# Gated recurrence and ternary-weight feed-forward block with layer norms and residuals

A Trainium2 kernel in raw Bass for eight cores, and a series of changes to it. Each change is traced through the code, then its result is given.

Each row tile is normalized from DVE statistics, POOL powers and an ACT Identity activation, then transposed by an SP DMA into `xnT`; PE multiplies it with the bf16 weights in `wt`, ACT applies Sigmoid and Tanh, and DVE runs `tensor_tensor_scan`. The recurrence is transposed back on PE, and the result goes to `x1_d`. Meanwhile the feed-forward weights are reduced to ternary FP8 values in slabs, and two later phases multiply with them, partly through seven-product block schemes. The phases lay different buffers over the same SBUF bytes. Ordering between engines is explicit: `Line` keeps one instruction list per engine, `do` adds 1 to the engine's semaphore, `dma` adds 16 to a slot's semaphore, and the marks that they return are what later instructions wait for.

## The inputs

The reference program's inputs, by name, type and shape, before any split over the cores:

~~~text
L0_attn_x: float32 [16, 2048, 2048]
L0_attn_W: float32 [4096, 2048]
L0_attn_b: float32 [4096]
L0_ffn_w_fc: float32 [5120, 2048]
L0_ffn_w_proj: float32 [2048, 5120]
~~~

## The kernel

This version passes the check below. Parts that the changes do not touch are left out, as marked.

~~~python
import contextlib
import numpy as np
import concourse.bass as bass
import concourse.mybir as mybir
from concourse.bass_utils import run_bass_kernel_spmd
F32 = mybir.dt.float32
BF16 = mybir.dt.bfloat16
FP8 = mybir.dt.float8e4
AF = mybir.ActivationFunctionType
ALU = mybir.AluOpType
AX = mybir.AxisListType
T, C, D, H = 4096, 2048, 4096, 5120
SEQ = 2048
EPS = 1e-5
P = 128
KC = C // P
NP = C // P
CHA = 256
NA = T // CHA
TA = CHA // P
CHF = 512
NF = T // CHF
TF = CHF // P
HT = H // P
NCB = C // 512
HG = 2
NW = 5
NST = 4
NPC = 5
HH = HT // 2
NS = 14
NZ = 7
QDT = FP8
class Line:
    def __init__(self, sem):
        self.sem, self.n, self.todo, self.seen = sem, 0, [], {}
    def wait(self, *marks):
        for m in marks:
            if m is None:
                continue
            if isinstance(m, list):
                self.wait(*m)
                continue
            sem, v = m
            if self.seen.get(sem.name, 0) >= v:
                continue
            self.seen[sem.name] = v
            self.todo.append(lambda e, sem=sem, v=v: e.wait_ge(sem, v))
    def do(self, f, *marks):
        self.wait(*marks)
        self.n += 1
        sem = self.sem
        self.todo.append(lambda e: f(e).then_inc(sem, 1))
        return (sem, self.n)
    def quiet(self, f, *marks):
        self.wait(*marks)
        self.todo.append(f)
    def dma(self, slot, f, *marks):
        self.wait(*marks)
        slot.n += 16
        sem, n = slot.sem, slot.n
        self.todo.append(lambda e: f(e).then_inc(sem, 16))
        return (sem, n)
    def play(self, e):
        for f in self.todo:
            f(e)
class Slot:
    def __init__(self, sem):
        self.sem, self.n = sem, 0
class op:
    @staticmethod
    def activation(*a, **k):
        return lambda e: e.activation(*a, **k)
    @staticmethod
    def bn_aggr(*a, **k):
        return lambda e: e.bn_aggr(*a, **k)
    @staticmethod
    def bn_stats(*a, **k):
        return lambda e: e.bn_stats(*a, **k)
    @staticmethod
    def copy(*a, **k):
        return lambda e: e.copy(*a, **k)
    @staticmethod
    def dma_start(*a, **k):
        return lambda e: e.dma_start(*a, **k)
    @staticmethod
    def matmul(*a, **k):
        return lambda e: e.matmul(*a, **k)
    @staticmethod
    def memset(*a, **k):
        return lambda e: e.memset(*a, **k)
    @staticmethod
    def scalar_tensor_tensor(*a, **k):
        return lambda e: e.scalar_tensor_tensor(*a, **k)
    @staticmethod
    def tensor_copy(*a, **k):
        return lambda e: e.tensor_copy(*a, **k)
    @staticmethod
    def tensor_reduce(*a, **k):
        return lambda e: e.tensor_reduce(*a, **k)
    @staticmethod
    def tensor_scalar(*a, **k):
        return lambda e: e.tensor_scalar(*a, **k)
    @staticmethod
    def tensor_tensor(*a, **k):
        return lambda e: e.tensor_tensor(*a, **k)
    @staticmethod
    def tensor_tensor_scan(*a, **k):
        return lambda e: e.tensor_tensor_scan(*a, **k)
    @staticmethod
    def transpose(*a, **k):
        return lambda e: e.transpose(*a, **k)
def build_program():
    nc = bass.Bass("TRN2", target_bir_lowering=False)
    x_d = nc.dram_tensor("x", [T // P, P, C], F32, kind="ExternalInput").ap()
    w_d = nc.dram_tensor("W", [NP, 2, 2, P, 8 * P], F32, kind="ExternalInput").ap()
    bT_d = nc.dram_tensor("bT", [P, D // P], F32, kind="ExternalInput").ap()
    wfc_d = nc.dram_tensor("wfc", [HT, 2, P, 8 * P], F32, kind="ExternalInput").ap()
    wpj_d = nc.dram_tensor("wpj", [2, HH, 2, P, 2 * 512], F32, kind="ExternalInput").ap()
    id32_d = nc.dram_tensor("id32", [P, P], F32, kind="ExternalInput").ap()
    out_d = nc.dram_tensor("out", [T // P, P, C], F32, kind="ExternalOutput").ap()
    x1_d = nc.dram_tensor("x1_s", [T // P, P, C], F32).ap()
    qfc_d = nc.dram_tensor("qfc_s", [HT, P, KC * P], QDT).ap()
    xh_d = nc.dram_tensor("xh_s", [T // P, P, C], BF16).ap()
    w7_d = nc.dram_tensor("w7_s", [7, P, 2, HH, 512], QDT).ap()
    h_d = nc.dram_tensor("h_s", [T // P, P, HT * P], BF16).ap()
    est = contextlib.ExitStack()
    sem = lambda n: est.enter_context(nc.semaphore(n))
    slots = lambda n, k: [Slot(sem(f"{n}{i}")) for i in range(k)]
    with est:
        PE, DVE, ACT, POOL, SP = (Line(sem("s_" + n)) for n in ("pe", "dve", "act", "pool", "sp"))
        def sb(stack, n, s, d):
            return stack.enter_context(nc.sbuf_tensor(n, s, d))
# ... lines 134 to 136 left out
        def columns(name, names, w):
            t = sb(est, name, [P, w * len(names)], F32)
            return {n: t[:, w * i:w * i + w] for i, n in enumerate(names)}
# ... lines 140 to 144 left out
        sm = columns("sm", ("mv1", "mv2", "mv3", "mv4"), 2)
        s1 = columns("s1", ("ve1", "rs1", "nm1", "ve2", "rs2", "ve3", "rs3", "nm3", "ve4", "rs4", "sc4", "bs4"), 1)
        nm2 = sb(est, "nm2", [P, T // P], F32)
        cm = contextlib.ExitStack()
        xin = sb(cm, "xin", [P, C], F32)
        xn = sb(cm, "xn", [P, C], BF16)
        slab = [sb(cm, f"slab{i}", [P, 1024], F32) for i in range(3)]
        xr = sb(cm, "xr", [P, C], F32)
        qst = [sb(cm, f"qst{i}", [P, 1024], QDT) for i in range(3)]
        xn3 = sb(cm, "xn3", [P, C], BF16)
        cm.close()
        cp = contextlib.ExitStack()
        xb = [sb(cp, f"xb{i}", [P, C // 2], F32) for i in range(2)]
        y = [sb(cp, f"y{i}", [P, C], F32) for i in range(2)]
        hs1 = sb(cp, "hs1", [P, HH, P], BF16)
        pc_b = [sb(cp, f"pc{i}", [P, HH, P], BF16) for i in range(3, NPC)]
        cp.close()
        cw = contextlib.ExitStack()
        sb(cw, "gap0", [P, 12 * 1024], FP8)
        xr2 = sb(cw, "xr2", [P, C], F32)
        sb(cw, "gap1", [P, 12 * 1024], FP8)
        NX = 4
        hTx = sb(cw, "hTx", [P, NX, CHA], F32)
        cw.close()
        cf = contextlib.ExitStack()
        wx1 = sb(cf, "wx1", [P, 4, 3, 1024], QDT)
        sb(cf, "gap2", [P, 12 * 1024], FP8)
        hst_b = [sb(cf, f"hst_b{i}", [P, TF, HG, P], BF16) for i in range(NST)]
        wx2 = sb(cf, "wx2", [P, 1, 3, 1024], QDT)
        cf.close()
        sb(est, "below", [P, 39 * 1024], FP8)
        psA = [est.enter_context(nc.psum_tensor(f"psA{i}", [P, 512], F32)) for i in range(4)]
        psB = est.enter_context(nc.psum_tensor("psB", [P, 2048], F32))
        bankA = [t[:, :] for t in psA]
        bankB = [psB[:, i * 512:(i + 1) * 512] for i in range(4)]
        ra = contextlib.ExitStack()
        wt = sb(ra, "wt", [P, NP, 2, KC * P], BF16)
        xnT = [sb(ra, f"xnT{i}", [P, KC, CHA], BF16) for i in range(2)]
        gt = [sb(ra, f"gt{i}", [P, CHA], F32) for i in range(2)]
        NHT = 21
        hTr = sb(ra, "hTr", [P, NHT, CHA], F32)
        ra.close()
        rs = contextlib.ExitStack()
        sb(rs, "gap5", [P, 146 * 1024], FP8)
        xs = sb(rs, "xs", [P, C], F32)
        rs.close()
        rf = contextlib.ExitStack()
        xn1T0 = sb(rf, "xn1T0", [P, KC, CHF], BF16)
        zb = [sb(rf, f"zb{i}", [P, CHF], F32) for i in range(NZ)]
        wq = sb(rf, "wq", [P, HT, KC * P], QDT)
        xn1T1 = sb(rf, "xn1T1", [P, KC, CHF], BF16)
        q4 = [sb(rf, f"q4_{i}", [P, 4, 512], QDT) for i in range(2)]
        q5 = [sb(rf, f"q5_{i}", [P, 5, 512], QDT) for i in range(2)]
        tx = sb(rf, "tx", [P, KC // 2, CHF // 2], BF16)
        wx0 = sb(rf, "wx0", [P, 9, 3, 1024], QDT)
        rf.close()
        xn1T = [xn1T0, xn1T1]
        wx = [t[:, g] for t, n in ((wx0, 9), (wx1, 4), (wx2, 1)) for g in range(n)]
        rh = contextlib.ExitStack()
        sb(rh, "gap3", [P, 126 * 1024], FP8)
        hst_a = [sb(rh, f"hst_a{i}", [P, TF, HG, P], BF16) for i in range(NST)]
        rh.close()
        rp = contextlib.ExitStack()
        pc = [sb(rp, f"pc{i}", [P, HH, P], BF16) for i in range(3)] + pc_b
        hs0 = sb(rp, "hs0", [P, HH, P], BF16)
        w7 = {}
        w7_half = lambda m, c: w7.__setitem__((m, c), sb(rp, f"w7_{m}{c}", [P, HH, 512], QDT))
        w7_half(6, 1)
        for m in (3, 4, 1, 2):
            w7_half(m, 0)
            w7_half(m, 1)
        w7_half(6, 0)
        sb(rp, "gap4", [P, 6 * 1024], FP8)
        for m in (5, 7):
            w7_half(m, 0)
            w7_half(m, 1)
        rp.close()
        hsum = [hs0, hs1]
        d_c = slots("d_c", 1)[0]
        d_xh = slots("d_xh", 1)[0]
        d_w = slots("d_slab", NW)
        d_xin = slots("d_xin", 1)[0]
        d_tr = slots("d_tr", 2)
        d_xr = slots("d_xr", 2)
        d_xb = slots("d_xb", 2)
        d_st = slots("d_st", 2)
        d_q7 = slots("d_q7", 2)
        d_q = slots("d_q", 3)
        d_wq = slots("d_wq", 10)
        d_wp = slots("d_wp", 7)
        d_hs = slots("d_hs", NST)
        d_pc = slots("d_pc", NPC)
        SP.dma(d_c, op.dma_start(out=bT[:, :], in_=bT_d[:, :]))
        t_const = SP.dma(d_c, op.dma_start(out=id32[:, :], in_=id32_d[:, :]))
        t_half = DVE.do(op.memset(mhalf[:, :], -0.5))
        ring = {"at": 0, "of": 4}
        bank_free = {("A", i): None for i in range(4)} | {("B", i): None for i in range(4)}
        wt_read = {}
        x1_mark = {}
        def next_bank():
            n = ring["at"] % ring["of"]
            ring["at"] += 1
            return ("AB"[n // 4], n % 4), (bankA + bankB)[n]
        xnT_mark = {k: [] for k in range(NA)}
        xnT_free = [None, None]
        xn1T_mark = {q: [] for q in range(NF)}
        xn1T_free = [None, None]
        free = {"xin": None, "xn": None, "nm1": None, "rs1": None, "rs2": None,
                "xn3": None, "nm3": None, "mv1": None, "mv3": None, "xr": None, "rs4": None, "sc4": None, "bs4": None}
        def scaling(n, st, src, t_in):
            mv, ve, rs, nm = sm[f"mv{n}"], s1[f"ve{n}"], s1[f"rs{n}"], s1[f"nm{n}"]
            for j in range(4):
                t = DVE.do(op.bn_stats(st[:, 6 * j:6 * j + 6], src[:, 512 * j:512 * j + 512]), t_in)
            t = DVE.do(op.bn_aggr(mv, st[:, :]), t, free[f"mv{n}"])
            DVE.do(op.tensor_scalar(out=ve, in0=mv[:, 1:2], scalar1=EPS, scalar2=None, op0=ALU.add), t)
            t = DVE.do(op.tensor_scalar(out=mv[:, 0:1], in0=mv[:, 0:1], scalar1=-1.0, scalar2=None, op0=ALU.mult), t)
            t = POOL.do(op.tensor_tensor(out=rs, in0=ve, in1=mhalf[:, :], op=ALU.pow), t, t_half, free[f"nm{n}"])
            t = POOL.do(op.tensor_tensor(out=nm, in0=mv[:, 0:1], in1=rs, op=ALU.mult), t)
            free[f"mv{n}"] = t
            return t
        def ln_stats(src, t_in):
            return scaling(1, st1, src, t_in)
        def ln_norm(src, t, out=None):
            free["nm1"] = t = ACT.do(op.activation(
                out=(xn if out is None else out)[:, :], in_=src[:, :], func=AF.Identity,
                bias=s1["nm1"], scale=s1["rs1"]), t, free["xn"] if out is None else None)
            return t
        def ln_transpose(n, t, src=None):
            k, tt = divmod(n, TA)
            t = SP.dma(d_tr[k % 2] if src is None else d_xb[1], op.dma_start(
                out=xnT[k % 2][:, :, tt * P:(tt + 1) * P], in_=(xn if src is None else src)[:, :], transpose=True),
                t, xnT_free[k % 2])
            if src is None:
                free["xn"] = t
            xnT_mark[k].append(t)
            return t
        def ln_load(n):
            return SP.dma(d_xin, op.dma_start(out=xin[:, :], in_=x_d[n]), free["xin"])
        def rows():
            t_in = ln_load(TA)
            yield
            for n in range(TA, T // P):
                t = ln_stats(xin, t_in)
                yield
                t = ln_norm(xin, t)
                free["xin"] = t
                yield
                if n + 1 < T // P:
                    t_in = ln_load(n + 1)
                yield
                ln_transpose(n, t)
                yield
        xh_mark = {}
        def x3_load(q, tiles=range(TF)):
            for tt in tiles:
                n = q * TF + tt
                xn1T_mark[q].append(SP.dma(d_tr[q % 2], op.dma_start(
                    out=xn1T[q % 2][:, :, tt * P:(tt + 1) * P], in_=xh_d[n], transpose=True),
                    xh_mark[n], xn1T_free[q % 2]))
        qfc_mark = {}
        stage = [s[:, :] for s in slab] + [xr[:, 0:1024], xr[:, 1024:2048]]
        slab_free = [None] * NW
        q_free = [None] * 3
        nslab = [0]
        def slab_load(src, n=3):
            i = nslab[0] % n
            nslab[0] += 1
            t = SP.dma(d_w[i], op.dma_start(out=stage[i], in_=src), slab_free[i])
            return i, t
        acc_free, acc_end = [None], [None]
        phase = [""]
        half = [False]
        def abs_pass(srcs):
            phase[0] = "abs"
            ahead = []
            for n in range(len(srcs)):
                while len(ahead) < min(3, len(srcs) - n):
                    ahead.append(slab_load(srcs[n + len(ahead)]))
                i, t = ahead.pop(0)
                acc_end[0] = slab_free[i] = ACT.do(op.activation(out=stage[i], in_=stage[i], func=AF.Abs,
                                                    accum_out=acc[:, n:n + 1]), t, acc_free[0])
                yield
        def tern_pass(srcs, thr, dst, marks):
            phase[0] = "tern"
            ahead = []
            def lower(n, i, t):
                return ACT.do(op.activation(out=qst[n % 3][:, :], in_=stage[i], func=AF.Sign, scale=1.0 - 2.0 ** -24,
                                            bias=thr, saturate=False), t, q_free[n % 3])
            def store(n, t):
                q_free[n % 3] = marks[n] = SP.dma(d_q[n % 3], op.dma_start(out=dst(n), in_=qst[n % 3][:, :]), t)
            done = None
            for n in range(len(srcs)):
                while len(ahead) < min(3, len(srcs) - n):
                    ahead.append(slab_load(srcs[n + len(ahead)]))
                i, t = ahead.pop(0)
                k = n % 3
                t = lower(n, i, t)
                if done is not None:
                    store(n - 1, done)
                half[0] = True
                yield
                half[0] = False
                slab_free[i] = done = DVE.do(op.scalar_tensor_tensor(
                    out=qst[k][:, :], in0=stage[i], scalar=thr, in1=qst[k][:, :],
                    op0=ALU.is_gt, op1=ALU.min, saturate=False), t)
                yield
            store(len(srcs) - 1, done)
        def mean_abs(n, am, thr, nthr):
            t = DVE.do(op.tensor_reduce(out=amc["red"][:, :], in_=acc[:, 0:n], axis=AX.X, op=ALU.add),
                       acc_end[0])
            acc_free[0] = t
            ones = stage[0][:, 0:P]
            t = DVE.do(op.memset(ones, 1.0), slab_free[0])
            yield
            yield
            yield
            key, bank = next_bank()
            slab_free[0] = t = PE.do(op.matmul(bank[:, 0:1], ones, amc["red"][:, :], start=True, stop=True),
                                     t, bank_free[key])
            yield
            t = DVE.do(op.tensor_scalar(out=amc[am][:, :], in0=bank[:, 0:1], scalar1=1.0 / (H * C),
                                        scalar2=EPS, op0=ALU.mult, op1=ALU.max), t)
            bank_free[key] = t
            t = DVE.do(op.tensor_scalar(out=amc[thr][:, :], in0=amc[am][:, :], scalar1=0.7,
                                        scalar2=None, op0=ALU.mult), t)
            t = DVE.do(op.tensor_scalar(out=amc[nthr][:, :], in0=amc[thr][:, :], scalar1=-1.0,
                                        scalar2=None, op0=ALU.mult), t)
            DVE.wait(t)
            ACT.wait(t)
        def prep_fc():
            fcs = [wfc_d[ht, k] for ht in range(HT) for k in range(2)]
            yield from abs_pass(fcs)
            yield from mean_abs(80, "am_fc", "thr_fc", "nthr_fc")
            yield from tern_pass(fcs, amc["thr_fc"][:, :],
                                 lambda n: qfc_d[n // 2][:, (n % 2) * 1024:(n % 2 + 1) * 1024], qfc_mark)
        q7_free = [[], []]
        q7_done = []
        def prep_pj(start):
# ... lines 383 to 391 left out
            def q4_half(n):
                return q4[(n // 2) % 2][:, 2 * (n % 2):2 * (n % 2) + 2, :].rearrange("p a n -> p (a n)")
            def lower(n, i, t):
                return ACT.do(op.activation(out=q4_half(n), in_=stage[i], func=AF.Sign, scale=1.0 - 2.0 ** -24,
                                            bias=amc["thr_pj"][:, :], saturate=False), t, *q7_free[(n // 2) % 2])
            def store(u, t):
                k, c, g = u % 2, u // HH, u % HH
                SP.dma(d_q7[k], op.dma_start(out=w7_d[0:2, :, c, g, :].rearrange("a p n -> p a n"),
                                             in_=q4[k][:, 0::3, :]), t)
                q7_free[k] = [SP.dma(d_q7[k], op.dma_start(
                    out=w7_d[2:7, :, c, g, :].rearrange("a p n -> p a n"), in_=q5[k][:, :, :]), t)]
            done = low = None
            for n in range(len(pjs)):
                if done is not None:
                    store(n // 2 - 1, done)
                    done = None
# ... lines 408 to 410 left out
                k, h = (n // 2) % 2, n % 2
                dst = q4_half(n)
                if low is None:
                    low = lower(n, i, t)
                t = DVE.do(op.scalar_tensor_tensor(
                    out=dst, in0=stage[i], scalar=amc["thr_pj"][:, :], in1=dst,
                    op0=ALU.is_gt, op1=ALU.min, saturate=False), low)
                slab_free[i] = t
                half[0] = True
                yield
                half[0] = False
# ... lines 422 to 428 left out
                if ahead:
                    low = lower(n + 1, *ahead[0])
                yield
            store(2 * HH - 1, done)
# ... lines 433 to 435 left out
        w_ahead = []
        def w_prefetch(n, depth):
            while len(w_ahead) < min(depth, len(w_todo) - n):
                a = w_todo[n + len(w_ahead)]
                w_ahead.append(slab_load(w_d[a[0], a[1], a[2]], NW))
        def w_load():
            for n, (j, r, k) in enumerate(w_todo):
                w_prefetch(n, NW)
                i, t = w_ahead.pop(0)
                dst = wt[:, j, r, k * 1024:(k + 1) * 1024]
                if r == 0:
                    t = DVE.do(op.tensor_copy(out=dst, in_=stage[i]), t)
                else:
                    t = ACT.do(op.copy(out=dst, in_=stage[i]), t)
                slab_free[i] = t
                w_mark[j, r, k] = t
                if k == 1:
                    yield
        hT_mark = {}
        hT_free = [None] * (NHT + NX)
        gt_free = [None, None]
        gt_at, ngt = {}, [0]
        def hid(k, j):
            n = k * NP + j
            return NHT + n if n < NX else (n - NX) % NHT
        def hT(k, j, a, b):
            i = hid(k, j)
            return hTr[:, i, a:b] if i < NHT else hTx[:, i - NHT, a:b]
        def gemm1(k, j):
            key, bank = next_bank()
            PE.wait(bank_free[key], *xnT_mark[k])
            for role in range(2):
                if k == 0:
                    PE.wait(w_mark[j, role, 0], w_mark[j, role, 1])
                for ct in range(KC):
                    f = op.matmul(
                        bank[:, role * CHA:(role + 1) * CHA], wt[:, j, role, ct * P:(ct + 1) * P],
                        xnT[k % 2][:, ct, :], start=(ct == 0), stop=(ct == KC - 1))
                    if role == 1 and ct == KC - 1:
                        t = PE.do(f)
                    else:
                        PE.quiet(f)
            wt_read[j] = t
            if j == NP - 1:
                xnT_free[k % 2] = t
            return key, bank, t
        def scan(k, j, key, bank, t):
            n, i = ngt[0] % 2, hid(k, j)
            ngt[0] += 1
            if k % (SEQ // CHA) == 0:
                init, t0 = 0.0, None
            else:
                init, t0 = hT(k - 1, j, CHA - 1, CHA), hT_mark[k - 1, j]
            ACT.do(op.activation(out=gt[n][:, :], in_=bank[:, 0:CHA], func=AF.Sigmoid,
                                 bias=bT[:, j:j + 1]), t, t_const, gt_free[n])
            t = ACT.do(op.activation(out=hT(k, j, 0, CHA), in_=bank[:, CHA:2 * CHA], func=AF.Tanh,
                                     bias=bT[:, NP + j:NP + j + 1]), hT_free[i])
            bank_free[key] = t
            t = DVE.do(op.tensor_tensor_scan(
                out=hT(k, j, 0, CHA), data0=gt[n][:, :], data1=hT(k, j, 0, CHA), initial=init,
                op0=ALU.mult, op1=ALU.add), t, t0)
            gt_free[n] = t
            hT_mark[k, j] = t
        t_trans = {}
        def trans(k, tt, pairs):
            for j in pairs:
                i = hid(k, j)
                PE.wait(hT_mark[k, j], *(bank_free["B", b] for b in range(4)), t_const)
                t = PE.do(op.transpose(
                    psB[:, j * P:(j + 1) * P], hT(k, j, tt * P, (tt + 1) * P), id32[:, :]))
                t_trans[k, tt] = t
                if tt == TA - 1:
                    hT_free[i] = t
        class Back:
            def __init__(self, k):
                self.k, self.t, self.buf, self.t_x = k, {}, {}, {}
            def x(self, tt):
                row = self.k * TA + tt
                other = self.k == 0 and tt == 1
                self.buf[tt] = xr2 if other else xr
                before = slab_free[0:2] if other else [free["xr"], slab_free[3], slab_free[4]]
                self.t_x[tt] = POOL.dma(d_xr[other], op.dma_start(out=self.buf[tt][:, :], in_=x_d[row]), *before)
            def s(self, tt):
                for j in range(4):
                    tb = DVE.do(op.bn_stats(st2[:, 6 * j:6 * j + 6], psB[:, 512 * j:512 * j + 512]),
                                t_trans[self.k, tt])
                t = DVE.do(op.bn_aggr(sm["mv2"][:, :], st2[:, :]), tb)
                t = DVE.do(op.tensor_scalar(out=s1["ve2"][:, :], in0=sm["mv2"][:, 1:2], scalar1=EPS,
                                            scalar2=None, op0=ALU.add), t)
                self.t[tt] = POOL.do(op.tensor_tensor(out=s1["rs2"][:, :], in0=s1["ve2"][:, :], in1=mhalf[:, :],
                                                      op=ALU.pow), t, t_half, free["rs2"])
            def t_(self, tt):
                buf = self.buf[tt]
                row = self.k * TA + tt
# ... lines 530 to 538 left out
                x1_mark[row] = POOL.dma(d_st[buf is xr2], op.dma_start(out=x1_d[row], in_=buf[:, :]), t)
            def s3(self, tt):
                self.t[tt] = scaling(3, st2, self.buf[tt], self.t[tt])
            def n3(self, tt):
                row, buf = self.k * TA + tt, self.buf[tt]
                t = ACT.do(op.activation(out=xn3[:, :], in_=buf[:, :], func=AF.Identity,
# ... lines 545 to 559 left out
        def wq_load(g):
            wq_mark[g] = SP.dma(
                d_wq[g], op.dma_start(out=wq[:, 4 * g:4 * g + 4, :], in_=qfc_d[4 * g:4 * g + 4].rearrange("a p c -> p a c")),
                wt_read[4 + g], *(qfc_mark[8 * g + m] for m in range(8)))
        def z_next():
            i = nz[0] % NZ
            nz[0] += 1
            return i
        def hst_next():
            i = nhst[0] % NST
            nhst[0] += 1
            return i
        def hst_of(q, i):
            return (hst_b if q else hst_a)[i]
        def h_store(q, i, ht, t):
            m = POOL.dma(d_hs[i], op.dma_start(
                out=h_d[q * TF:(q + 1) * TF, :, ht * P:(ht + HG) * P].rearrange("a p c -> p a c"),
                in_=hst_of(q, i)[:, :, :, :].rearrange("p a s b -> p a (s b)")), t)
            hst_free[i] = [m]
            h_mark[q].append(m)
# ... lines 580 to 605 left out
        def wq_of(g, r, c):
            return wq[:, g + HH * (r - 1), (c - 1) * K2 * P:c * K2 * P]
        def wx_make(g, *marks):
            DVE.wait(wq_mark[g // 4], wq_mark[(g + HH) // 4], *marks)
            for n, (a, b) in enumerate((((1, 1), (2, 2)), ((1, 1), (1, 2)), ((2, 1), (2, 2)))):
                t = DVE.do(op.tensor_tensor(out=wx[g][:, n, :], in0=wq_of(g, *a), in1=wq_of(g, *b), op=ALU.add,
                                            saturate=False))
            wx_mark[g] = t
        def wx_place(g):
            DVE.do(op.tensor_tensor(out=wq_of(g, 1, 2), in0=wq_of(g, 1, 2), in1=wq_of(g, 2, 2), op=ALU.subtract,
                                    saturate=False), wx_mark[g], fc_read[g + HH])
            wx_mark[g] = DVE.do(op.tensor_tensor(out=wq_of(g, 2, 1), in0=wq_of(g, 1, 1), in1=wq_of(g, 2, 1),
                                                 op=ALU.subtract, saturate=False))
        def w_operand(g, m, ct):
            c = slice(ct * P, (ct + 1) * P)
            if m in (1, 5, 2):
                return wx[g][:, {1: 0, 5: 1, 2: 2}[m], c]
            return wq_of(g, *{3: (1, 1), 4: (2, 2), 7: (1, 2), 6: (2, 1)}[m])[:, c]
        def b_of(x, r, c):
            return x[:, (r - 1) * K2:r * K2, (c - 1) * T2:c * T2]
        t_mark = {}
        def t_make(q):
            x, o = xn1T[q % 2], xn1T[(q + 1) % 2]
            at["t"] = {3: b_of(o, 1, 1), 1: b_of(o, 1, 2), 7: b_of(o, 2, 1), 4: b_of(o, 2, 2), 6: tx[:, :, :],
                       5: b_of(x, 2, 2), 2: b_of(x, 1, 1)}
            DVE.wait(fc_read[HT - 1], st_end[0], *xn1T_mark[q])
            for m, a, b, o in ((3, (1, 2), (2, 2), ALU.subtract), (1, (1, 1), (2, 2), ALU.add),
                               (7, (2, 1), (2, 2), ALU.add), (4, (2, 1), (1, 1), ALU.subtract),
                               (6, (1, 1), (1, 2), ALU.add)):
                t_mark[q, m] = DVE.do(op.tensor_tensor(out=at["t"][m], in0=b_of(x, *a), in1=b_of(x, *b), op=o))
        def seven(q, g):
# ... lines 637 to 639 left out
            def put(r, c, bank, t):
                zi[r, c] = z = z_next()
                zm[r, c] = ACT.do(op.copy(out=zb[z][:, :], in_=bank), t, z_free[z])
                return zm[r, c]
            def add(r, c, bank, t, how="add"):
                z = zb[zi[r, c]][:, :]
                a, b, o = {"add": (z, bank, ALU.add), "sub": (z, bank, ALU.subtract), "rsub": (bank, z, ALU.subtract)}[how]
                zm[r, c] = DVE.do(op.tensor_tensor(out=z, in0=a, in1=b, op=o), t, zm[r, c])
                return zm[r, c]
# ... lines 649 to 659 left out
            for m in (5, 2, 3, 1, 7, 4, 6):
                key, bank = next_bank()
                PE.wait(bank_free[key], t_mark.get((q, m)), wx_mark[g], wx_mark[g + 1])
                for s in range(2):
                    for ct in range(K2):
# ... lines 665 to 695 left out
        NPR = T // P // 2
# ... lines 697 to 703 left out
        st4_free = [None, None]
        def w7_load(m, *marks):
            for c in range(2):
                w7_mark[m] = SP.dma(d_wp[m - 1], op.dma_start(out=w7[m, c][:, :, :], in_=w7_d[W7_AT[m]][:, c]),
                                    *marks, *q7_done)
        def a_load(p, r, c):
            i, marks = pc_free.pop(0)
            t = 2 * p + r - 1
            a_at[p, r, c] = i
            a_mark[p, r, c] = SP.dma(d_pc[i], op.dma_start(
                out=pc[i][:, :, :], in_=h_d[t][:, (c - 1) * HH * P:c * HH * P].rearrange("p (a b) -> p a b", a=HH)),
                *marks, *h_mark[t // TF])
        def a_of(p, rc):
            return pc[a_at[p, rc // 10, rc % 10]]
        def a_sum(p, m, a, b, o):
            i = nsum[0] % 2
            nsum[0] += 1
            t = DVE.do(op.tensor_tensor(out=hsum[i][:, :, :], in0=a_of(p, a)[:, :, :], in1=a_of(p, b)[:, :, :], op=o),
                       a_mark[p, a // 10, a % 10], a_mark[p, b // 10, b % 10], *s_free[i])
            s_mark[p, m] = (i, t)
            return t
        def product(p, m, use):
# ... lines 726 to 734 left out
            for c in range(2):
                key, bank = next_bank()
                PE.wait(bank_free[key])
                for ht in range(HH):
                    f = op.matmul(bank, lhs[:, ht, :], w7[m, c][:, ht, :], start=(ht == 0), stop=(ht == HH - 1))
                    if ht == HH - 1:
                        t = PE.do(f)
                    else:
                        PE.quiet(f)
                bank_free[key] = use(c, bank, t)
# ... lines 745 to 748 left out
        def y_at(r, h, c):
            return y[r - 1][:, ((h - 1) * 2 + c) * 512:((h - 1) * 2 + c + 1) * 512]
        def y_set(r, h, c, bank, t):
            y_mark[r, h, c] = ACT.do(op.copy(out=y_at(r, h, c), in_=bank), t, *y_free[r - 1])
            return y_mark[r, h, c]
# ... lines 754 to 762 left out
        def use3(c, bank, t):
            y_set(1, 2, c, bank, t)
            return y_set(2, 2, c, bank, t)
        def use1(c, bank, t):
            m = y_set(1, 1, c, bank, t)
            DVE.wait(m)
            return y_add(2, 2, c, bank, t)
        def use5(c, bank, t):
            y_add(1, 2, c, bank, t, last=True)
            return y_add(1, 1, c, bank, t, "sub")
        def use7(c, bank, t):
            return y_add(1, 1, c, bank, t)
        def use4(c, bank, t):
            m = y_set(2, 1, c, bank, t)
            DVE.wait(m)
            return y_add(1, 1, c, bank, t, "sub", last=True)
        def use2(c, bank, t):
            y_add(2, 1, c, bank, t, "rsub", last=True)
            return y_add(2, 2, c, bank, t, "sub")
        def use6(c, bank, t):
            return y_add(2, 2, c, bank, t, last=True)
        def xb_load(t):
            for i in range(2):
                k = nxb[0] % 2
                nxb[0] += 1
                xb_mark[t, i] = SP.dma(d_xb[k], op.dma_start(out=xb[k][:, :], in_=x1_d[t][:, i * 1024:(i + 1) * 1024]),
                                       xb_free[k], x1_mark[t])
        def ln4(t, r, pieces):
            m = DVE.do(op.bn_aggr(sm["mv4"][:, :], st4[r - 1][:, :]), *(y_mark[r, h, c] for h in (1, 2) for c in (0, 1)),
                       free["bs4"])
            st4_free[r - 1] = m
            m = DVE.do(op.tensor_scalar(out=s1["ve4"][:, :], in0=sm["mv4"][:, 1:2],
                                        scalar1=amc["amsq_pj"][:, :], scalar2=EPS,
                                        op0=ALU.mult, op1=ALU.add), m)
            m = POOL.do(op.tensor_tensor(out=s1["rs4"][:, :], in0=s1["ve4"][:, :], in1=mhalf[:, :],
                                         op=ALU.pow), m, t_half, free["rs4"])
            m = DVE.do(op.tensor_scalar(out=s1["sc4"][:, :], in0=s1["rs4"][:, :],
                                        scalar1=amc["am_pj"][:, :], scalar2=None, op0=ALU.mult), m, free["sc4"])
            free["rs4"] = m
            mb = DVE.do(op.scalar_tensor_tensor(
                out=s1["bs4"][:, :], in0=sm["mv4"][:, 0:1], scalar=-1.0, in1=s1["sc4"][:, :],
                op0=ALU.mult, op1=ALU.mult), m, free["bs4"])
            mb = DVE.do(op.tensor_tensor(out=s1["bs4"][:, :], in0=s1["bs4"][:, :], in1=nm2[:, t:t + 1], op=ALU.add), mb)
            w = 1024 // pieces
            for i in range(2):
                x = xb[i]
                for j in range(pieces):
                    c = slice(j * w, (j + 1) * w)
                    cy = slice(i * 1024 + j * w, i * 1024 + (j + 1) * w)
                    m = ACT.do(op.activation(out=x[:, c], in_=x[:, c], func=AF.Identity,
                                             bias=s1["bs4"][:, :]), mb, xb_mark[t, i])
                    free["bs4"] = m
                    m = DVE.do(op.scalar_tensor_tensor(
                        out=x[:, c], in0=y[r - 1][:, cy], scalar=s1["sc4"][:, :], in1=x[:, c],
                        op0=ALU.mult, op1=ALU.add), m)
                    free["sc4"] = m
                    xb_free[i] = POOL.dma(d_st[i], op.dma_start(out=out_d[t][:, cy], in_=x[:, c]), m)
            y_free[r - 1] = [m]
        def pair(p):
# ... lines 822 to 838 left out
            m4 = product(p, 4, use4)
            pc_free.append((a_at[p, 2, 2], [m4, t2]))
            ln4(2 * p, 1, 1)
            if nxt:
                a_load(p + 1, 1, 2)
                a_load(p + 1, 2, 1)
            product(p, 2, use2)
            xb_load(2 * p + 1)
            if nxt:
                a_sum(p + 1, 1, 11, 22, ALU.add)
            product(p, 6, use6)
            ln4(2 * p + 1, 2, 1 if nxt else 2)
        def step(g, n=1):
            for _ in range(n):
                if g is None or next(g, "end") == "end":
                    return
        def drain(g):
            for _ in g:
                pass
        PREP = prep_fc()
        owed = [0.0]
        def prep_steps(g, rate):
            owed[0] += rate
            while owed[0] >= 1.0:
                owed[0] -= 1.0
                step(g)
        t_a = SP.dma(d_xin, op.dma_start(out=xin[:, :], in_=x_d[0]))
        t_b = SP.dma(d_xb[0], op.dma_start(out=xs[:, :], in_=x_d[1]))
        w_prefetch(0, NW)
        wl = w_load()
        t_a = ln_stats(xin, t_a)
        step(wl, 1)
        free["xin"] = t_a = ln_norm(xin, t_a)
        t_b = ln_stats(xs, t_b)
        ln_transpose(0, t_a)
        t_b = ln_norm(xs, t_b, xn3)
        hT_free[0:8] = [t_b] * 8
        step(wl, 1)
        hT_free[NHT + 3] = ln_transpose(1, t_b, xn3)
        step(wl, 1)
        ROWS = rows()
        step(ROWS)
        BACK = {3: "s0", 4: "t0", 5: "q0", 7: "s1 n0", 8: "x1", 11: "t1", 12: "q1", 14: "n1"}
        def back_do(back, parts):
            for p in parts.split():
                part = {"x": back.x, "s": back.s, "t": back.t_, "q": back.s3, "n": back.n3}[p[0]]
                part(int(p[1]))
        def back_slot(back, j):
            if j < 3:
                trans(back.k, 0, [12 + j])
            back_do(back, BACK.get(j, ""))
        def back_late(back, j):
            if j == 2:
                trans(back.k, 0, [15])
            if j == 5:
                trans(back.k, 1, range(NP))
        AHEAD = 9
        for j in range(NP):
            step(wl, 2 if j else 1)
            if j >= 13:
                trans(0, 0, range(11) if j == 13 else [j - 3])
            scan(0, j, *gemm1(0, j))
            if j >= NP - AHEAD:
                scan(1, j - (NP - AHEAD), *gemm1(1, j - (NP - AHEAD)))
            step(ROWS, {0: 2, 1: 2, 2: 2, 3: 2, 12: 1, 13: 1, 14: 1}.get(j, 0))
        back = Back(0)
        late = []
        for j in range(AHEAD, NP):
            n = j - AHEAD
            step(ROWS, {0: 2, 2: 2, 3: 1}.get(n, 0))
            if n == 0:
                trans(0, 0, [13, 14, 15])
            back_do(back, {0: "x0 x1", 1: "s0", 2: "t0", 3: "q0", 4: "s1 n0", 5: "t1", 6: "q1"}.get(n, ""))
            late.append((j, gemm1(1, j)))
            if n == 2:
                trans(0, 1, range(NP))
                free["xn3"] = t_trans[0, 1]
            if n >= 2:
                for m, g in late:
                    scan(1, m, *g)
                late = []
        q_free = [t_trans[0, 1]] * 3
        for k in range(2, NA):
            last = k == NA - 1
            for j in range(NP):
                if k == 2 and j == 0:
                    first, back = back, Back(1)
                    back_do(first, "n1")
                    back_do(back, "x0")
                    trans(1, 0, range(12))
                back_slot(back, j)
                if j >= 13:
# ... lines 931 to 935 left out
                elif j in (0, 2, 3, 4, 8, 10, 11, 12):
                    step(ROWS)
                twice = phase[0] == "tern" and j in (6, 9)
                if phase[0] != "tern":
                    step(PREP, (k, j) > (2, 0))
                elif j in (1, 2, 6, 9, 10, 13, 14, 15):
                    step(PREP)
                if last and j in (11, 13):
                    wq_load((j - 11) // 2)
# ... lines 945 to 947 left out
                if half[0]:
                    step(PREP)
                if twice:
                    step(PREP, 2)
            back = Back(k)
            back_do(back, "x0")
# ... lines 954 to 956 left out
        def prep_two(rate):
            prep_steps(PREP2, rate)
            if half[0]:
                step(PREP2)
        for ht in range(HT):
            if ht < NP:
                back_slot(back, ht)
                if ht == NP - 1:
                    a_end = (PE.sem, PE.n), (DVE.sem, DVE.n), (ACT.sem, ACT.n), *q_free
            if ht in (15, 21, 27, 33):
                x3_load(1, [(ht - 15) // 6])
# ... lines 968 to 976 left out
        q7_free[0] = q7_free[1] = [m for f in hst_free for m in f]
        hst_free = [[free["xr"]] + f for f in hst_free]
        ring["of"], ring["at"] = 8, 0
        plain = list(range(NS, HH)) + list(range(HH + NS, HT))
        FIRST = 2
        for q in range(1, NF):
# ... lines 983 to 991 left out
            for g in range(0, NS, 2):
                for n, _ in enumerate(seven(q, g)):
                    if not last and n < 6:
                        prep_two(0.34 if phase[0] == "abs" else 0.28)
            xn1T_free[(q + 1) % 2] = st_end[0]
            if last:
# ... lines 998 to 1004 left out
            for n, ht in enumerate(plain[FIRST:]):
                if not last:
                    if n == 0:
                        x3_load(q + 1)
                    if n < 8:
                        prep_two(1.6 if phase[0] == "abs" else 0.97)
                elif n == 6:
                    w7_load(4, fc_read[HH - 1])
# ... lines 1013 to 1021 left out
        xb_free = [st_end[0], st_end[0]]
        y_free = [[st_end[0], *slab_free[:3]], [st_end[0], *slab_free[:3]]]
        a_sum(0, 1, 11, 22, ALU.add)
        for p in range(NPR):
            pair(p)
        for s in d_st:
            SP.wait((s.sem, s.n))
            POOL.wait((s.sem, s.n))
        with nc.Block() as block:
            @block.sync
            def _(e):
                SP.play(e)
            @block.tensor
            def _(e):
                PE.play(e)
            @block.vector
            def _(e):
                DVE.play(e)
            @block.scalar
            def _(e):
                ACT.play(e)
            @block.gpsimd
            def _(e):
                POOL.play(e)
# ... lines 1046 to 1064 left out
~~~

## The check

Each version is built for the chip and then run in the instruction-level simulator with its race detector on. The run must end, and the outputs must be finite and agree with the reference within bounds. A version can fail by a data race (a PSUM bank conflict among them), a semaphore race, a deadlock, NaN or inf, wrong values, a read of memory that it has not written, or a refusal by the build. The simulator fills memory that was never written with NaN and refuses most reads of bytes that still belong to an earlier tile.

## Change 1, to the kernel above

~~~diff
--- before.py
+++ after.py
@@ -184,10 +184,6 @@
         NHT = 21
         hTr = sb(ra, "hTr", [P, NHT, CHA], F32)
         ra.close()
-        rs = contextlib.ExitStack()
-        sb(rs, "gap5", [P, 146 * 1024], FP8)
-        xs = sb(rs, "xs", [P, C], F32)
-        rs.close()
         rf = contextlib.ExitStack()
         xn1T0 = sb(rf, "xn1T0", [P, KC, CHF], BF16)
         zb = [sb(rf, f"zb{i}", [P, CHF], F32) for i in range(NZ)]
@@ -269,15 +265,12 @@
                 out=(xn if out is None else out)[:, :], in_=src[:, :], func=AF.Identity,
                 bias=s1["nm1"], scale=s1["rs1"]), t, free["xn"] if out is None else None)
             return t
-        def ln_transpose(n, t, src=None):
+        def ln_transpose(n, t):
             k, tt = divmod(n, TA)
-            t = SP.dma(d_tr[k % 2] if src is None else d_xb[1], op.dma_start(
-                out=xnT[k % 2][:, :, tt * P:(tt + 1) * P], in_=(xn if src is None else src)[:, :], transpose=True),
-                t, xnT_free[k % 2])
-            if src is None:
-                free["xn"] = t
+            t = SP.dma(d_tr[k % 2], op.dma_start(out=xnT[k % 2][:, :, tt * P:(tt + 1) * P], in_=xn[:, :],
+                                                 transpose=True), t, xnT_free[k % 2])
+            free["xn"] = t
             xnT_mark[k].append(t)
-            return t
         def ln_load(n):
             return SP.dma(d_xin, op.dma_start(out=xin[:, :], in_=x_d[n]), free["xin"])
         def rows():
@@ -863,18 +856,14 @@
                 owed[0] -= 1.0
                 step(g)
         t_a = SP.dma(d_xin, op.dma_start(out=xin[:, :], in_=x_d[0]))
-        t_b = SP.dma(d_xb[0], op.dma_start(out=xs[:, :], in_=x_d[1]))
-        w_prefetch(0, NW)
+        t_b = SP.dma(d_xb[0], op.dma_start(out=xr[:, :], in_=x_d[1]))
+        w_prefetch(0, 3)
         wl = w_load()
-        t_a = ln_stats(xin, t_a)
+        free["xin"] = t_a = ln_norm(xin, ln_stats(xin, t_a))
+        ln_transpose(0, t_a)
+        slab_free[3] = slab_free[4] = t_b = ln_norm(xr, ln_stats(xr, t_b))
         step(wl, 1)
-        free["xin"] = t_a = ln_norm(xin, t_a)
-        t_b = ln_stats(xs, t_b)
-        ln_transpose(0, t_a)
-        t_b = ln_norm(xs, t_b, xn3)
-        hT_free[0:8] = [t_b] * 8
-        step(wl, 1)
-        hT_free[NHT + 3] = ln_transpose(1, t_b, xn3)
+        ln_transpose(1, t_b)
         step(wl, 1)
         ROWS = rows()
         step(ROWS)
@@ -894,13 +883,13 @@
                 trans(back.k, 1, range(NP))
         AHEAD = 9
         for j in range(NP):
-            step(wl, 2 if j else 1)
+            step(ROWS, {0: 2, 1: 2, 2: 2, 3: 2, 12: 1, 13: 1, 14: 1}.get(j, 0))
+            step(wl, 2)
             if j >= 13:
                 trans(0, 0, range(11) if j == 13 else [j - 3])
             scan(0, j, *gemm1(0, j))
             if j >= NP - AHEAD:
                 scan(1, j - (NP - AHEAD), *gemm1(1, j - (NP - AHEAD)))
-            step(ROWS, {0: 2, 1: 2, 2: 2, 3: 2, 12: 1, 13: 1, 14: 1}.get(j, 0))
         back = Back(0)
         late = []
         for j in range(AHEAD, NP):
~~~

The change drops the buffer xs, loads the second row tile into xr and normalizes it into xn, transposes it on d_tr[0], prefetches three weight slabs instead of five, and steps ROWS before wl. Two things are to be checked: whether the loads into stage[3] and stage[4] start only after ln_norm has read xr, and whether the second ln_norm writes xn only after the first transpose has read it.

`stage[3]` and `stage[4]` are the two halves of xr, which now receives `x_d[1]` on `d_xb[0]`. `w_prefetch(0, 3)` fills stages 0 to 2 only. DVE's `bn_stats` on xr wait for that load, and the activation that reads xr waits for the POOL result computed from them, so its ACT mark covers both reads. The mark is in `slab_free[3]` and `slab_free[4]` before `step(wl, 1)` lets `w_prefetch(n, NW)` issue the next two loads, and `slab_load` passes `slab_free[i]` to SP. Both loads start after xr has been read.

`ln_transpose(0, t_a)` takes `d_tr[0]` to 16 and stores that mark in `free["xn"]`. The second `ln_norm` has `out=None`, so ACT waits for the 16 before it writes xn. `ln_transpose(1, t_b)` waits for that activation, so 32 can only follow a completed 16, and PE's two waits on the slot for row tiles 0 and 1 are unambiguous.

Before `gemm1(0, j)` there are 2 + 2(j + 1) = 2j + 4 steps of wl, as many as 3 + 1 + 2j, so `w_mark` holds the same entries.

Verdict: it passes the check.

Result: the version passed the check.

## Change 2, to the kernel above

~~~diff
--- before.py
+++ after.py
@@ -271,9 +271,9 @@
             return t
         def ln_transpose(n, t, src=None):
             k, tt = divmod(n, TA)
-            t = SP.dma(d_tr[k % 2] if src is None else d_xb[1], op.dma_start(
-                out=xnT[k % 2][:, :, tt * P:(tt + 1) * P], in_=(xn if src is None else src)[:, :], transpose=True),
-                t, xnT_free[k % 2])
+            t = SP.dma(d_tr[k % 2], op.dma_start(out=xnT[k % 2][:, :, tt * P:(tt + 1) * P],
+                                                 in_=(xn if src is None else src)[:, :], transpose=True),
+                       t, xnT_free[k % 2])
             if src is None:
                 free["xn"] = t
             xnT_mark[k].append(t)
@@ -867,7 +867,7 @@
         w_prefetch(0, NW)
         wl = w_load()
         t_a = ln_stats(xin, t_a)
-        step(wl, 1)
+        step(wl, 2)
         free["xin"] = t_a = ln_norm(xin, t_a)
         t_b = ln_stats(xs, t_b)
         ln_transpose(0, t_a)
@@ -875,7 +875,6 @@
         hT_free[0:8] = [t_b] * 8
         step(wl, 1)
         hT_free[NHT + 3] = ln_transpose(1, t_b, xn3)
-        step(wl, 1)
         ROWS = rows()
         step(ROWS)
         BACK = {3: "s0", 4: "t0", 5: "q0", 7: "s1 n0", 8: "x1", 11: "t1", 12: "q1", 14: "n1"}
@@ -894,13 +893,13 @@
                 trans(back.k, 1, range(NP))
         AHEAD = 9
         for j in range(NP):
-            step(wl, 2 if j else 1)
+            step(ROWS, {0: 2, 1: 2, 2: 2, 3: 2, 12: 1, 13: 1, 14: 1}.get(j, 0))
+            step(wl, 2)
             if j >= 13:
                 trans(0, 0, range(11) if j == 13 else [j - 3])
             scan(0, j, *gemm1(0, j))
             if j >= NP - AHEAD:
                 scan(1, j - (NP - AHEAD), *gemm1(1, j - (NP - AHEAD)))
-            step(ROWS, {0: 2, 1: 2, 2: 2, 3: 2, 12: 1, 13: 1, 14: 1}.get(j, 0))
         back = Back(0)
         late = []
         for j in range(AHEAD, NP):
~~~

The change counts every transpose of ln_transpose on d_tr[k % 2], including the one that reads xn3, and regroups the early steps of wl and ROWS. Two things are to be checked: whether each wait on d_tr[0], such as the one through free["xn"], can be satisfied only by the transposes it stands for, and whether w_mark holds each entry that gemm1 waits on when it is called.

`ln_transpose(0, t_a)` reads xn and takes `d_tr[0]` from 0 to 16; that mark goes to `free["xn"]` and `xnT_mark[0]`. `ln_transpose(1, t_b, xn3)` also has k = 0, so it takes the same slot from 16 to 32. It waits for the activation into xn3 and for `xnT_free[0]`, which is None. That activation reads xs and has `out` set, so it does not wait for `free["xn"]`. Nothing holds the second transpose until the first has completed.

The Trainium skill's page "DMA: Bandwidth & Descriptors" says that a DMA's 16 is collected engine by engine, and that two DMAs in flight on one semaphore can fill each other's count. `PE.wait(bank_free[key], *xnT_mark[k])` in `gemm1(0, 0)` heads PE's queue and waits for `d_tr[0]` at 16, which either transpose can supply. PE waits for 32 next, so its data would be whole. ACT waits only for 16 before row 2's activation overwrites xn, which the first transpose may still be reading.

The wl steps are not at fault: 2j + 5 precede `gemm1(0, j)`, against 2j + 4 in the kernel above. PE's wait on `d_tr[0]` remains ambiguous.

Verdict: it fails with a semaphore race.

Result: the version failed with a semaphore race.

~~~text
SemaphoreRace: PE (I-1542) waits for semaphore $113 d_tr0 >= 16, which can be met by SP (I-62) (incremented it to 16) and also by SP (I-67) (incremented it to 32): on hardware the wait may pass after either.
~~~

## Change 3, on top of change 1

~~~diff
--- before.py
+++ after.py
@@ -324,16 +324,16 @@
                 return ACT.do(op.activation(out=qst[n % 3][:, :], in_=stage[i], func=AF.Sign, scale=1.0 - 2.0 ** -24,
                                             bias=thr, saturate=False), t, q_free[n % 3])
             def store(n, t):
-                q_free[n % 3] = marks[n] = SP.dma(d_q[n % 3], op.dma_start(out=dst(n), in_=qst[n % 3][:, :]), t)
+                q_free[n % 3] = marks[n] = POOL.dma(d_q[n % 3], op.dma_start(out=dst(n), in_=qst[n % 3][:, :]), t)
             done = None
             for n in range(len(srcs)):
                 while len(ahead) < min(3, len(srcs) - n):
                     ahead.append(slab_load(srcs[n + len(ahead)]))
                 i, t = ahead.pop(0)
                 k = n % 3
-                t = lower(n, i, t)
                 if done is not None:
                     store(n - 1, done)
+                t = lower(n, i, t)
                 half[0] = True
                 yield
                 half[0] = False
~~~

The change issues the stores of tern_pass from the POOL queue instead of SP, and emits the store of the previous slab before lower rather than after it. Two things are to be checked: whether lower overwrites qst[n % 3] only after the POOL store of its previous contents has completed, and whether wq_load on SP waits through qfc_mark for all the POOL stores whose bytes it reads.

`store(n, t)` still uses slot `d_q[n % 3]`, still waits for the DVE mark `done`, and still records its mark in `q_free[n % 3]` and `marks[n]`. In trip n, `store(n - 1, done)` sets index (n - 1) % 3, while `lower` waits for index n % 3, which store n - 3 set in trip n - 2. The indices differ, so the swap changes no mark that `lower` takes. From the fourth slab on, ACT overwrites `qst[n % 3]` only after the POOL store of its previous contents has delivered its 16. Store n waits for DVE, which waits for that `lower`, so each slot has one store in flight and each count stands for one store.

`dst(n)` is half n % 2 of `qfc_d[n // 2]`. `wq_load(g)` reads `qfc_d[4 * g:4 * g + 4]`, the stores 8g to 8g + 7, and waits for exactly those eight `qfc_mark` entries. These are semaphore counts, so SP needs no shared queue with the stores.

No yield lies between the swapped lines, so every entry exists at the same step. POOL's new waits name DVE instructions emitted earlier, which cannot close a circle.

Verdict: it passes the check.

Result: the version passed the check.

## Change 4, to the kernel above

~~~diff
--- before.py
+++ after.py
@@ -867,7 +867,7 @@
         w_prefetch(0, NW)
         wl = w_load()
         t_a = ln_stats(xin, t_a)
-        step(wl, 1)
+        step(wl, 2)
         free["xin"] = t_a = ln_norm(xin, t_a)
         t_b = ln_stats(xs, t_b)
         ln_transpose(0, t_a)
@@ -875,7 +875,6 @@
         hT_free[0:8] = [t_b] * 8
         step(wl, 1)
         hT_free[NHT + 3] = ln_transpose(1, t_b, xn3)
-        step(wl, 1)
         ROWS = rows()
         step(ROWS)
         BACK = {3: "s0", 4: "t0", 5: "q0", 7: "s1 n0", 8: "x1", 11: "t1", 12: "q1", 14: "n1"}
@@ -894,13 +893,13 @@
                 trans(back.k, 1, range(NP))
         AHEAD = 9
         for j in range(NP):
-            step(wl, 2 if j else 1)
+            step(ROWS, {0: 2, 1: 2, 2: 2, 3: 2, 12: 1, 13: 1, 14: 1}.get(j, 0))
+            step(wl, 2)
             if j >= 13:
                 trans(0, 0, range(11) if j == 13 else [j - 3])
             scan(0, j, *gemm1(0, j))
             if j >= NP - AHEAD:
                 scan(1, j - (NP - AHEAD), *gemm1(1, j - (NP - AHEAD)))
-            step(ROWS, {0: 2, 1: 2, 2: 2, 3: 2, 12: 1, 13: 1, 14: 1}.get(j, 0))
         back = Back(0)
         late = []
         for j in range(AHEAD, NP):
~~~

The change takes two steps of wl before the first ln_norm and none after the second transpose, then steps ROWS before wl and gemm1 in the loop, with two wl steps at every j. Two things are to be checked: whether each wait in the reordered queues can be met by work that does not stand behind it, and whether w_mark and xnT_mark are complete when gemm1 reads them.

A wait takes a mark that an earlier `do` or `dma` returned, so every wait points at an instruction emitted before it, in the new order too, and no circle can form. Row 2's activation waits through `free["xn"]` for 16 on `d_tr[0]`. Row 0's transpose alone supplies it: `ln_transpose(1, t_b, xn3)` counts on `d_xb[1]`, and the next user of the slot, row 4's transpose, is emitted in the second loop behind the mark of `gemm1(0, 15)`. Row 3's activation waits for 16 on `d_tr[1]`, and the transpose that brings 32 waits for that activation.

Three steps of wl stand before the loop and 2(j + 1) more before `gemm1(0, j)`, together 2j + 5. The kernel above has 3 + 1 + 2j = 2j + 4 at the same call, so each `w_mark` entry it finds is present here.

`xnT_mark[0]` has both marks before the loop. ROWS takes one step there and two in each of passes 0 to 3: one load, then four steps for row 2 and four for row 3. `xnT_mark[1]` is complete in pass 3, ahead of `gemm1(1, 0)` in pass 7.

Verdict: it passes the check.

Result: the version passed the check.
